# A change to a kernel

A Trainium2 kernel in raw Bass. Each change is traced through the code before it is run; then its result is given, and at the end why.

## The inputs

From the reference program:

~~~python
kernel_name = 'mk_flamingo_gated_d2_seqx_r8_62fad8'
~~~

The reference program's inputs, by name, type and shape:

~~~text
x: float32 [128, 64, 128]
ctx_1024: float32 [128, 64, 128]
mask_BxS2_bf0: bool [128, 64]
g_xattn: float32 [2]
g_ffn: float32 [2]
L0_xattn_Wq: float32 [128, 128]
L0_xattn_bq: float32 [128]
L0_xattn_Wk: float32 [128, 128]
L0_xattn_bk: float32 [128]
L0_xattn_Wv: float32 [128, 128]
L0_xattn_bv: float32 [128]
L0_xattn_Wo: float32 [128, 128]
L0_xattn_bo: float32 [128]
L0_ffn_W1: float32 [8, 128, 512]
L0_ffn_b1: float32 [8, 512]
L0_ffn_W2: float32 [8, 512, 128]
L0_ffn_b2: float32 [8, 128]
L0_ffn_Wr: float32 [128, 8]
L0_ffn_br: float32 [8]
L1_xattn_Wq: float32 [128, 128]
L1_xattn_bq: float32 [128]
L1_xattn_Wk: float32 [128, 128]
L1_xattn_bk: float32 [128]
L1_xattn_Wv: float32 [128, 128]
L1_xattn_bv: float32 [128]
L1_xattn_Wo: float32 [128, 128]
L1_xattn_bo: float32 [128]
L1_ffn_sim_matrix: float32 [128, 16]
L1_ffn_gates: float32 [16]
L1_ffn_q_proj: float32 [16, 128, 128]
L1_ffn_k_proj: float32 [16, 128, 128]
L1_ffn_v_proj: float32 [16, 128, 128]
L1_ffn_o_proj: float32 [16, 128, 128]
~~~

## The kernel

This version passes the check below. Parts that the changes do not touch are left out, as marked.

~~~python
from contextlib import ExitStack
import numpy as np
import concourse.bass as bass
from concourse import mybir
ALU = mybir.AluOpType
ACT = mybir.ActivationFunctionType
AX_X = mybir.AxisListType.X
F32 = mybir.dt.float32
F32R = mybir.dt.float32r
BF16 = mybir.dt.bfloat16
I32 = mybir.dt.int32
U32 = mybir.dt.uint32
U8 = mybir.dt.uint8
P = 128
SEQS, LEN, D = 128, 64, 128
N = SEQS * LEN
HEADS, HD = 16, 8
UNIT = 256
# ... lines 19 to 39 left out
    def wait(self):
        self.eng.wait_ge(self.sem, self.unit * self.per_unit + self.n)
# ... lines 42 to 48 left out
def flamingo(nc, a, out):
    ctx = ExitStack()
    with ctx:
# ... lines 52 to 64 left out
        earlier = sb("earlier", [P, P], BF16)
# ... lines 66 to 163 left out
        x3 = [sb(f"x3{b}", [P, 2, D]) for b in range(2)]
# ... lines 165 to 180 left out
        qkv = [sb(f"qkv{t}", [P, 3, D]) for t in range(2)]
# ... lines 182 to 190 left out
        pbT = sb("pbT", [P, UNIT])
# ... lines 192 to 197 left out
        m0 = bank("m0")
# ... lines 199 to 201 left out
        po = bank("po")
        part_bank = ((s_bank[0], s_bank[1], po), (s_bank[2], s_bank[3], tb))
        names = ("vec_ln", "pool_ln", "rstd_ready", "xn_ready", "residual_ready",
                 "xc_in_psum", "xcT_ready", "qk_in_psum", "qk_ready", "v_in_psum", "v_ready", "scores_in_psum",
                 "vec_max", "scores_ready", "exp_ready", "probT_in_psum", "probT_ready", "pv_in_psum",
                 "vec_rden", "heads_ready", "oT_in_psum", "oT_ready", "y_in_psum", "x_mid_ready", "pad_row_ready",
                 "pool_pad", "vec_ln2", "pool_ln2", "rstd2_ready", "xn2_ready", "x1T_in_psum", "x1T_ready",
# ... lines 209 to 218 left out
        dense_used = [sem(f"dense_used_{t}") for t in range(2)]
# ... lines 220 to 223 left out
        fnames = ("nrm_steps", "nrm_ready", "gate_steps", "gate_logits", "wexp_ready", "w_ready",
                  "hn_lo_ready", "oh_lo_ready", "qk1_in_psum", "qk1_ready", "s1_in_psum",
                  "s1_ready", "p1_ready", "vec_s1", "vec_p1", "pn_ready", "pT_in_psum", "pT_ready", "o1_in_psum",
                  "o1_ready", "osum_ready", "res_ready")
# ... lines 228 to 238 left out
        def exists(unit):
            return not isinstance(unit, int) or 0 <= unit < UNITS
        def wait(eng, semaphore, count):
            if not isinstance(count, int) or count > 0:
                eng.wait_ge(semaphore, count)
# ... lines 244 to 342 left out
        def _(g):
# ... lines 344 to 423 left out
            def residual(layer, v, par):
                q = s[layer]
                g.wait_ge(x_loaded[layer][par], (8 + 8 * layer) * (v - par + 2))
                wait(g, q["x_mid_ready"], v - 1)
# ... lines 428 to 463 left out
            def body1(u, par):
# ... lines 465 to 478 left out
                if exists(w):
                    g.wait_ge(q["x1T_ready"], w + 1)
                    g.tensor_tensor(hn_lo[:, :], hnT[:, :], hn_hi[:, :], ALU.subtract)\
                        .then_inc(f["hn_lo_ready"], 1)
                if exists(u - 2):
                    g.wait_ge(f["o1_ready"], u - 1)
# ... lines 485 to 488 left out
                def add(into, cols, part, before, k):
                    g.wait_ge(dense_used[1], part + k + 1)
# ... lines 491 to 496 left out
                if exists(w):
                    for k in range(1, E1):
                        add(qkv[1][:, :, :].rearrange("p c n -> p (c n)"), 3 * D, *tokens_part(w), k)
# ... lines 500 to 502 left out
        def _(act):
# ... lines 504 to 507 left out
            def copy_xcT(q, v):
                if exists(v):
                    act.wait_ge(q["xc_in_psum"], v + 1)
                    wait(act, q["v_in_psum"], v)
                    act.activation(xT[:, :], m0[:, 0:256], ACT.Copy)
                    act.activation(cT[:, :, :, :], bcast(m0[:, 256:512].rearrange("p (s k) -> p s k", s=4), 2, 2),
                                   ACT.Copy).then_inc(q["xcT_ready"], 1)
            def copy_v(q, v, par):
                if exists(v):
                    act.wait_ge(q["v_in_psum"], v + 1)
                    wait(act, q["pv_in_psum"], 4 * v - 4)
                    for half in range(2):
                        rows = slice(64 * half, 64 * half + 64)
                        ins = act.activation(
                            vb[par][rows, :, :, half, 0:HD],
                            m0[rows, :].rearrange("p (s r h d) -> p s r h d", s=4, r=8, h=2)[:, :, :, half, :],
                            ACT.Copy)
                    ins.then_inc(q["v_ready"], 1)
            def exp_quad(q, v, j):
                if exists(v):
                    act.wait_ge(q["scores_ready"], 4 * v + j + 1)
                    act.activation(prob[j][:, :, :, :], prob[j][:, :, :, :], ACT.Exp, scale=SCALE)\
                        .then_inc(q["exp_ready"], 1)
# ... lines 531 to 548 left out
            def copy_pT(q, u, j):
                if exists(u):
                    act.wait_ge(q["probT_in_psum"], 4 * u + j + 1)
                    wait(act, q["pv_in_psum"], 4 * u + j - 1)
                    act.activation(pT[j % 2][:, :, :, :], tb[:, :].rearrange("p (r t n) -> p r t n", r=2, t=2),
                                   ACT.Copy).then_inc(q["probT_ready"], 1)
            def copy_oT(q, u):
                if exists(u):
                    act.wait_ge(q["oT_in_psum"], u + 1)
                    wait(act, q["y_in_psum"], u)
                    act.activation(oT[:, :, :], m0[:, 0:256].rearrange("p (t n) -> p t n", t=2), ACT.Copy)\
                        .then_inc(q["oT_ready"], 1)
            def body0(u, par):
                q = s[0]
                copy_pT(q, u, 0)
                copy_oT(q, u - 1)
                exp_quad(q, u + 1, 0)
                apply_norm(0, u + 2, par)
                copy_pT(q, u, 1)
                if exists(u - 2):
                    act.wait_ge(q["logits_ready"], u - 1)
                    act.activation(ex[:, :, 0:E0], lg[:, :, 0:E0], ACT.Exp).then_inc(q["exp8_ready"], 1)
                copy_xcT(q, u + 2)
                exp_quad(q, u + 1, 1)
                copy_pT(q, u, 2)
                apply_second_norm(0, u - 1, lambda t: xr[1 - par][:, t, 0:D], lambda t: xr[1 - par][:, t, D:2 * D])
                exp_quad(q, u + 1, 2)
                copy_pT(q, u, 3)
                if exists(u - 1):
                    act.wait_ge(q["x1T_in_psum"], u)
                    act.activation(x1T[:, :, :], m0[:, 0:256].rearrange("p (t n) -> p t n", t=2), ACT.Copy)\
                        .then_inc(q["x1T_ready"], 1)
                copy_v(q, u + 2, par)
                exp_quad(q, u + 1, 3)
            units(act, body0)
            def slot(sl, n, par, rnd):
                if slot_exists(sl):
                    act.wait_ge(b["hT_in_psum"], sl + 1)
                    act.activation(hT[par][:, :], tb[:, :], ACT.Copy).then_inc(b["hT_ready"], 1)
                if slot_exists(sl + 3):
                    act.wait_ge(b["xT_in_psum"], sl + 4)
                    act.activation(xsT[1 - par][:, :], m0[:, 0:P], ACT.Copy).then_inc(b["xT_ready"], 1)
                if slot_exists(sl + 2):
                    act.wait_ge(b["h_ready"], sl + 3)
                    act.activation(hb[par][:, :], hb[par][:, :], ACT.Gelu).then_inc(b["gelu_ready"], 1)
            slots(act, slot)
            def body1(u, par):
                q = s[1]
                w = u - 2
                copy_pT(q, u, 0)
# ... lines 599 to 616 stand in the diff
                if exists(u - 1):
# ... lines 618 to 624 stand in the diff
                    act.activation(ohT[:, :], m0[:, 0:256], ACT.Copy).then_inc(f["o1_ready"], 1)
                copy_v(q, u + 2, par)
                exp_quad(q, u + 1, 3)
                if exists(u - 1):
                    act.wait_ge(q["logits_ready"], u)
                    act.activation(ex[:, :, :], lg[:, :, :], ACT.Exp).then_inc(f["wexp_ready"], 1)
                def scale(src, cols, weight, before, k, into):
                    if k > 0:
                        wait(act, dense_added, before + max(k - 2, 0))
                        into = scaled[k % 2][:, cols]
                    return act.activation(into, src, ACT.Copy, scale=weight)
                if exists(w):
                    part, before = outputs_part(w)
                    if not exists(u - 1):
                        act.wait_ge(f["res_ready"], w)
                    for k in range(4):
                        act.wait_ge(dense_filled[1], part + k + 1)
                        for e in range(4):
                            cols = slice(D * e, D * e + D)
                            ins = scale(part_bank[1][k % 3][:, cols], cols, wg[par][:, 1, 4 * k + e:4 * k + e + 1],
                                        before, k, osum[:, e, :])
                        ins.then_inc(dense_used[1], 1)
                if exists(u - 1):
                    part, before = tokens_part(u - 1)
                    act.wait_ge(f["w_ready"], u)
                    for k in range(E1):
                        act.wait_ge(dense_filled[1], part + k + 1)
                        scale(part_bank[1][(4 + k) % 3][:, 0:3 * D], slice(0, 3 * D), wg[1 - par][:, 1, k:k + 1], before, k,
                              qkv[1][:, :, :].rearrange("p c n -> p (c n)")).then_inc(dense_used[1], 1)
                if isinstance(u, int) and u < 0:
                    for c in (2 * u + 4, 2 * u + 5):
                        act.wait_ge(stage_loaded[c % 2], 64 * (c // 2 + 1))
                        act.activation(proj_hi[:, 4 * c:4 * c + 4, :, :].rearrange("p e c n -> p (e c n)"),
                                       stage[c % 2][:, :, :, :].rearrange("p e c n -> p (e c n)"), ACT.Copy)\
                            .then_inc(upper_ready, 1)
            units(act, body1)
        @block.vector
        def _(v):
            v.wait_ge(setup["consts"], 1)
            v.wait_ge(load["attn"], 16 * 8)
            v.wait_ge(load["small"], 16 * 15)
# ... lines 666 to 702 left out
            def second_stats(layer, u, x):
                q = s[layer]
                v.wait_ge(q["x_mid_ready"], u + 1)
                wait(v, q["xn2_ready"], u)
                if layer == 1:
                    wait(v, f["nrm_ready"], u)
                apart(v)
                stats(q["vec_ln2"], u, x, st6b, mvb)
            def shift_quad(q, w, j):
                if exists(w):
                    v.wait_ge(q["scores_in_psum"], 4 * w + j + 1)
                    step = Steps(v, q["vec_max"], w * QUADS + j, 1)
                    sc = s_bank[j][:, :].rearrange("p (a k) -> p a k", k=LEN)
                    step(v.tensor_reduce(mx[:, j, :], sc, AX_X, ALU.max))
                    wait(v, q["probT_in_psum"], 4 * w - 3 + j)
                    v.scalar_tensor_tensor(out=prob[j][:, :, :, :].rearrange("p r t k -> p (r t) k"), in0=sc,
                                           scalar=MASKED, in1=bcast(mx[:, j, :], LEN, 2),
                                           op0=ALU.max, op1=ALU.subtract).then_inc(q["scores_ready"], 1)
            def copy_qk(layer, w):
                q = s[layer]
                if exists(w):
# ... lines 724 to 726 left out
                    v.scalar_tensor_tensor(out=kx[:, :, :], in0=bcast(m1[:, 256:512], 4, 1),
                                           scalar=bcol[:, 2 * layer + 1:2 * layer + 2],
                                           in1=bcast(head_of[:, :], UNIT, 2), op0=ALU.add, op1=ALU.mult)\
                        .then_inc(q["qk_ready"], 1)
# ... lines 731 to 739 left out
            def add_residual(layer, u, par, dst):
                q = s[layer]
                v.wait_ge(q["y_in_psum"], u + 1)
                v.wait_ge(q["residual_ready"], u + 1)
                v.scalar_tensor_tensor(out=dst, in0=m1[:, 0:256].rearrange("p (t n) -> p t n", t=2),
                                       scalar=tg[:, layer:layer + 1], in1=xb[par][:, :, :],
                                       op0=ALU.mult, op1=ALU.add).then_inc(q["x_mid_ready"], 1)
# ... lines 747 to 792 left out
            def body0(u, par):
                q = s[0]
                first_stats(0, u + 2, par)
                shift_quad(q, u + 1, 0)
# ... lines 797 to 799 left out
                shift_quad(q, u + 1, 1)
                if exists(u - 1):
                    wait(v, scattered[1 - par], 16 * (u - 2 + par))
                    add_residual(0, u - 1, 1 - par, xr[1 - par][:, :, 0:D])
                    second_stats(0, u - 1, xr[1 - par])
                router_rank(u - 2)
                shift_quad(q, u + 1, 2)
                router_place(u - 2, par)
                copy_qk(0, u + 2)
                shift_quad(q, u + 1, 3)
# ... lines 810 to 875 left out
                                                 scalar=rnrm[:, t:t + 1], in1=sgate[:, :],
                                                 op0=ALU.mult, op1=ALU.subtract)
                ins.then_inc(f["gate_logits"], 1)
            def gate_top(u, step):
                v.wait_ge(f["gate_logits"], u + 1)
                apart(v)
                for t in range(2):
                    step.free(v.max(top[:, t, :], lg[:, t, :]))
                step.free(v.tensor_scalar(gm[:, :, :], lg[:, :, :], 0.0, None, ALU.is_gt))
            def gate_index(step):
                step.wait()
                apart(v)
                for t in range(2):
                    step.free(v.max_index(topi[:, t, :], top[:, t, :], lg[:, t, :]))
                step.free(v.tensor_scalar(idle[:, :], top[:, :, 0], 0.0, None, ALU.is_le))
                step.free(v.tensor_scalar(gtop[:, :], top[:, :, 0], 0.0, None, ALU.max))
            def gate_shift(step):
                step.wait()
                v.scalar_tensor_tensor(out=lg[:, :, :], in0=lg[:, :, :], scalar=0.0, in1=bcast(gtop[:, :], E1, 2),
                                       op0=ALU.max, op1=ALU.subtract).then_inc(s[1]["logits_ready"], 1)
                for k in range(2):
                    step.free(v.tensor_tensor(fb[:, k, :, :], iota[:, :, :],
                                              topi[:, :, k:k + 1].broadcast_to([P, 2, E1]), ALU.is_equal))
            def gate_mask(step):
                step.wait()
                step(v.tensor_tensor(fb[:, 0, :, :], fb[:, 0, :, :], fb[:, 1, :, :], ALU.add))
                step(v.tensor_tensor(fb[:, 0, :, :], fb[:, 0, :, :], bcast(idle[:, :], E1, 2), ALU.mult))
                step.free(v.tensor_tensor(gm[:, :, :], gm[:, :, :], fb[:, 0, :, :], ALU.add))
            def gate_softmax(u, step, w):
                v.wait_ge(f["wexp_ready"], u + 1)
                if not exists(u + 2):
                    wait(v, dense_used[1], 20 * (u - 1))
                step.wait()
                step(v.tensor_tensor(w[:, :, :], ex[:, :, :], gm[:, :, :], ALU.mult))
                step(v.tensor_reduce(den[:, :], w[:, :, :], AX_X, ALU.add))
                step(v.reciprocal(gate[:, :], den[:, :]))
                step.end()
                v.tensor_tensor(w[:, :, :], w[:, :, :], bcast(gate[:, :], E1, 2), ALU.mult)\
                    .then_inc(f["w_ready"], 1)
            def body1(u, par):
                q = s[1]
# ... lines 917 to 936 stand in the diff
                    step = Steps(v, f["vec_p1"], w, 2)
# ... lines 938 to 944 stand in the diff
                if exists(u - 1):
                    gate_norm(u - 1, gates)
                    gate_logits(u - 1, gates)
                    gate_top(u - 1, gates)
                normalise(q, u)
                if exists(u - 1):
                    gate_index(gates)
                for k in range(4):
                    if exists(u - 1):
                        if k == 0:
                            gate_shift(gates)
                        if k == 1:
                            gate_mask(gates)
                        if k == 2:
                            gate_softmax(u - 1, gates, wg[1 - par])
                    if exists(w):
                        part, _ = outputs_part(w)
                        v.wait_ge(dense_filled[0], part + k + 1)
                        v.tensor_tensor(outs[:, 4 * k:4 * k + 4, :],
                                        part_bank[0][k % 3][:, :].rearrange("p (e n) -> p e n", e=4),
                                        bcast(wg[par][:, 0, 4 * k:4 * k + 4], D, 2), ALU.mult)\
                            .then_inc(dense_used[0], 1)
                if exists(u - 1):
                    v.wait_ge(f["w_ready"], u)
                for k in range(E1):
                    if exists(u - 1):
                        part, _ = tokens_part(u - 1)
                        v.wait_ge(dense_filled[0], part + k + 1)
                        acc = qkv[0][:, :, :].rearrange("p c n -> p (c n)")
                        if k == 0:
                            v.tensor_scalar(acc, part_bank[0][4 % 3][:, 0:3 * D], wg[1 - par][:, 0, 0:1], None, ALU.mult)\
                                .then_inc(dense_used[0], 1)
                        else:
                            v.wait_ge(dense_used[0], part + k)
                            v.scalar_tensor_tensor(out=acc, in0=part_bank[0][(4 + k) % 3][:, 0:3 * D],
                                                   scalar=wg[1 - par][:, 0, k:k + 1], in1=acc,
                                                   op0=ALU.mult, op1=ALU.add).then_inc(dense_used[0], 1)
                    if exists(w):
                        if k in (2, 5):
                            half = slice(64 * (k // 5), 64 * (k // 5) + 64)
                            v.wait_ge(dense_used[0], outputs_part(w)[0] + 4)
# ... lines 986 to 991 left out
                        if k == 10:
                            v.wait_ge(f["osum_ready"], 3 * w + 3)
                            wait(v, out_sem[par], 8 * (w - par))
                            v.scalar_tensor_tensor(out=res[par][:, :, :], in0=oall[:, :, :],
                                                   scalar=tg[:, 3:4], in1=x3[par][:, :, :],
                                                   op0=ALU.mult, op1=ALU.add).then_inc(f["res_ready"], 1)
                if isinstance(u, int) and u < 0:
                    for c in (2 * u + 4, 2 * u + 5):
                        v.wait_ge(upper_ready, c + 1)
                        rows = slice(4 * c, 4 * c + 4)
                        v.tensor_tensor(proj_lo[:, rows, :, :].rearrange("p e c n -> p (e c n)"),
                                        stage[c % 2][:, :, :, :].rearrange("p e c n -> p (e c n)"),
                                        proj_hi[:, rows, :, :].rearrange("p e c n -> p (e c n)"), ALU.subtract)\
                            .then_inc(split_done, 1)
            units(v, body1)
        @block.tensor
        def _(pe):
            pe.wait_ge(setup["consts"], 1)
            pe.wait_ge(load["attn"], 16 * 8)
            pe.wait_ge(load["small"], 16 * 15)
            for k in range(4):
                ins = pe.transpose(s_bank[k][:, 0:P], wraw[:, k, :], ident[:, :])
            ins.then_inc(setup["tensor"], 1)
            pe.wait_ge(setup["vec_done"], 2)
            for l in range(2):
                pe.matmul(m1[:, P * l:P * l + P], bvb[:, l, :], wo[l][:, :], start=True, stop=True)
            pe.matmul(m1[:, 256:256 + E1], onesf[:, :], simq[:, :], start=True, stop=True)\
                .then_inc(setup["tensor"], 1)
            pe.wait_ge(setup["vec_done"], 10)
            def since(*users):
                for unit, semaphore, count in users:
                    if exists(unit):
                        pe.wait_ge(semaphore, count)
                        return
            def transpose_in(layer, v, par):
                q = s[layer]
                if exists(v):
                    since((v - 3, q["oT_ready"], v - 2), (v - 1, q["v_ready"], v))
                    pe.wait_ge(ctx_loaded[layer][par], 8 * (v - par + 2))
                    pe.wait_ge(q["xn_ready"], v + 1)
                    for t in range(2):
                        pe.transpose(m0[:, P * t:P * t + P], xn[:, t, :], ident[:, :])
                    for t in range(2):
                        ins = pe.transpose(m0[:, P * (2 + t):P * (3 + t)], cin[par][:, t, :], ident[:, :])
                    ins.then_inc(q["xc_in_psum"], 1)
            def queries_keys(layer, v):
                q = s[layer]
                if exists(v):
                    if layer == 0:
# ... lines 1041 to 1047 stand in the diff
                        .then_inc(q["qk_in_psum"], 1)
            def values(layer, v):
                q = s[layer]
                if exists(v):
                    if layer == 1:
                        since((v - 4, f["o1_ready"], v - 3), (v - 3, q["x1T_ready"], v - 2),
                              (v, q["xcT_ready"], v + 1))
                    else:
                        since((v - 3, q["x1T_ready"], v - 2), (v, q["xcT_ready"], v + 1))
                    for seq in range(4):
                        ins = pe.matmul(m0[:, P * seq:P * seq + P], cT[:, seq, :, :].rearrange("c a k -> c (a k)"),
                                        wv[layer][:, :], start=True, stop=True)
                    ins.then_inc(q["v_in_psum"], 1)
            def scores(layer, v, par, j):
                q = s[layer]
                if exists(v):
                    if j == 0:
                        pe.wait_ge(q["qk_ready"], v + 1)
                        if layer == 1:
                            pe.wait_ge(q["pad_row_ready"], v + 1)
                    if layer == 1 and j % 2 == 0:
                        wait(pe, dense_used[j // 2], 20 * v - 44)
                    wait(pe, q["scores_ready"], 4 * v - 3 + j)
                    if layer == 0:
                        mask, rows = mask_chunk, LEN
                    else:
                        mask, rows = mask_causal[par], LEN + 2
                    pe.matmul(s_bank[j][:, :], mask_rows[0:rows, :, :], mask[0:rows, :, :], start=True, stop=False,
                              skip_group_check=True)
                    quad = slice(32 * j, 32 * j + 32)
                    for seq in range(4):
                        t, half = divmod(seq, 2)
                        own = slice(LEN * seq, LEN * seq + LEN)
                        ins = pe.matmul(s_bank[j][64 * half:64 * half + 64, UNIT * t:UNIT * t + UNIT], qT[quad, own],
                                        kx[quad, :, own], start=False, stop=True, skip_group_check=True)
                    ins.then_inc(q["scores_in_psum"], 1)
            def transpose_probs(q, u, j):
                if exists(u):
                    pe.wait_ge(q["exp_ready"], 4 * u + j + 1)
                    wait(pe, q["probT_ready"], 4 * u + j)
                    if j == 0 and q is s[1]:
                        wait(pe, dense_used[1], 20 * u - 26)
                    for t in range(2):
                        for r in range(2):
                            col = P * (2 * t + r)
                            ins = pe.transpose(tb[:, col:col + P], prob[j][:, t, 2 * r:2 * r + 2, :], ident[:, :])
                    ins.then_inc(q["probT_in_psum"], 1)
            def weigh_values(q, u, par, j):
                if exists(u):
                    pe.wait_ge(q["probT_ready"], 4 * u + j + 1)
# ... lines 1098 to 1103 stand in the diff
                        for r in range(2):
                            col = 2 * VW * (8 * t + 2 * j + r)
                            ins = pe.matmul(po[64 * half:64 * half + 64, col:col + 2 * VW],
                                            pT[j % 2][:, t, r, 64 * half:64 * half + 64],
                                            vb[par][:, seq, 2 * j + r, :, :].rearrange("p h c -> p (h c)"),
                                            start=True, stop=True, skip_group_check=True)
                    ins.then_inc(q["pv_in_psum"], 1)
            def transpose_heads(layer, u):
                q = s[layer]
                if exists(u):
                    if layer == 0:
                        since((u + 2, q["v_ready"], u + 3), (u - 1, q["x1T_ready"], u))
                    else:
                        since((u + 2, q["v_ready"], u + 3), (u - 2, f["o1_ready"], u - 1))
                    pe.wait_ge(q["heads_ready"], u + 1)
                    for t in range(2):
                        ins = pe.transpose(m0[:, P * t:P * t + P], on[:, t, :], ident[:, :])
                    ins.then_inc(q["oT_in_psum"], 1)
            def output(layer, u):
                q = s[layer]
                if exists(u):
# ... lines 1125 to 1131 stand in the diff
                    ins.then_inc(q["y_in_psum"], 1)
            def normed_transpose(layer, w, src):
                q = s[layer]
                if exists(w):
                    since((w + 3, q["xcT_ready"], w + 4), (w, q["oT_ready"], w + 1))
                    pe.wait_ge(q["xn2_ready"], w + 1)
                    for t in range(2):
                        ins = pe.transpose(m0[:, P * t:P * t + P], src(t), ident[:, :])
                    ins.then_inc(q["x1T_in_psum"], 1)
            def router_logits(w):
                q = s[0]
                if exists(w):
                    since((w + 3, q["qk_ready"], w + 4), (w - 1, route["rank_steps"], 6 * w))
                    pe.wait_ge(q["x1T_ready"], w + 1)
                    for t in range(2):
                        ins = pe.matmul(m1[:, E0 * t:E0 * t + E0], x1T[:, t, :], wr[:, :], start=True, stop=True)
                    ins.then_inc(q["logits_in_psum"], 1)
            def router_rank(w):
                if exists(w):
                    since((w + 1, s[0]["x_mid_ready"], w + 2))
                    pe.wait_ge(route["onehot_ready"], 2 * w + 2)
                    for t in range(2):
                        pe.matmul(m1[:, E0 * t:E0 * t + E0], earlier[:, :], onehot[:, t, :], start=True, stop=False)
                        ins = pe.matmul(m1[:, E0 * t:E0 * t + E0], onesb[:, :], seen[:, t, :], start=False, stop=True)
                    ins.then_inc(route["rank_in_psum"], 1)
            def body0(u, par):
                q = s[0]
                scores(0, u + 1, 1 - par, 0)
                transpose_probs(q, u, 0)
                router_logits(u - 2)
                transpose_heads(0, u - 1)
                scores(0, u + 1, 1 - par, 1)
                transpose_probs(q, u, 1)
                weigh_values(q, u, par, 0)
                output(0, u - 1)
                transpose_in(0, u + 2, par)
                scores(0, u + 1, 1 - par, 2)
                router_rank(u - 2)
                transpose_probs(q, u, 2)
                weigh_values(q, u, par, 1)
                scores(0, u + 1, 1 - par, 3)
                queries_keys(0, u + 2)
                transpose_probs(q, u, 3)
                weigh_values(q, u, par, 2)
                normed_transpose(0, u - 1, lambda t: xr[1 - par][:, t, D:2 * D])
                weigh_values(q, u, par, 3)
# ... lines 1178 to 1181 left out
            pe.matmul(m1[:, 64:65], earlier[:, :], onesb[:, 0:1], start=True, stop=True)\
                .then_inc(routed["count_in_psum"], 1)
            pe.wait_ge(routed["table"], 2)
            pe.wait_ge(load["moe"], 16 * 4)
            def expert_of(sl):
                return pe.value_load(slot_e[0:1, bass.ds(sl, 1)], min_val=0, max_val=E0 - 1)
            def slot(sl, n, par, rnd):
                if slot_exists(sl):
                    wait(pe, b["hT_ready"], sl)
                    pe.wait_ge(b["gelu_ready"], sl + 1)
                    for j in range(FJ):
                        ins = pe.transpose(tb[:, P * j:P * j + P], hb[par][:, P * j:P * j + P], ident[:, :])
                    ins.then_inc(b["hT_in_psum"], 1)
                if slot_exists(sl + 2):
                    e = expert_of(sl + 2)
                    wait(pe, b["h_ready"], sl + 1)
                    pe.wait_ge(b["xT_ready"], sl + 3)
                    pe.matmul(s_bank[par][:, :], xsT[par][:, :], w1[:, bass.ds(e * F0, F0)], start=True, stop=True)\
                        .then_inc(b["h_in_psum"], 1)
                if slot_exists(sl + 3):
                    nx = (n + 3) % RING0
                    pe.wait_ge(slot_loaded[nx], 16 * (rnd + (n + 3) // RING0 + 1))
                    pe.transpose(m0[:, 0:P], xs[nx][:, D:2 * D], ident[:, :]).then_inc(b["xT_in_psum"], 1)
                if slot_exists(sl):
                    e = expert_of(sl)
                    wait(pe, b["vec_y"], sl)
                    pe.wait_ge(b["hT_ready"], sl + 1)
                    for j in range(FJ):
                        ins = pe.matmul(po[:, 0:D], hT[par][:, P * j:P * j + P],
                                        w2[:, bass.ds((e * FJ + j) * D, D)], start=(j == 0), stop=(j == FJ - 1))
                    ins.then_inc(b["y_in_psum"], 1)
            slots(pe, slot)
            pe.wait_ge(b["y_ready"], SLOTS)
            def expert_parts(bank, cols, at, hi, lo, of):
                tile = slice(P * at, P * at + P)
                pe.matmul(bank[:, 0:cols], hi[:, tile], of(proj_hi), start=True, stop=False)
                pe.matmul(bank[:, 0:cols], hi[:, tile], of(proj_lo), start=False, stop=False)
                return pe.matmul(bank[:, 0:cols], lo[:, tile], of(proj_hi), start=False, stop=True)
            def body1(u, par):
                q = s[1]
                w = u - 2
# ... lines 1223 to 1230 stand in the diff
                    for c in range(2):
                        for t in range(2):
# ... lines 1233 to 1240 stand in the diff
                    for t in range(2):
                        for half in range(2):
                            seq = slice(LEN * (2 * t + half), LEN * (2 * t + half) + LEN)
# ... lines 1244 to 1269 stand in the diff
                    else:
                        wait(pe, dense_used[0], tokens_part(u - 2)[0] + E1)
                    pe.wait_ge(q["x1T_ready"], u)
                    for t in range(2):
# ... lines 1274 to 1286 stand in the diff
                if exists(u + 1) and (exists(w) or exists(u - 1)):
                    pe.wait_ge(q["scores_ready"], 4 * u + 8)
                def part_bank_is_free(t, n, part):
                    if n - 3 >= (0 if exists(w) else 4):
                        pe.wait_ge(dense_used[t], part - 2)
                    elif not exists(u + 1) and n < 3:
                        pe.wait_ge(dense_used[t], part - n)
                    if n == 2:
                        since((u, q["heads_ready"], u + 1))
                if exists(w):
                    part, _ = outputs_part(w)
                    pe.wait_ge(f["oh_lo_ready"], w + 1)
                    for k in range(4):
                        for t in range(2):
                            part_bank_is_free(t, k, part + k)
                            expert_parts(part_bank[t][k % 3], 4 * D, t, oh_hi, oh_lo,
                                         lambda p: p[:, 4 * k:4 * k + 4, 3, :]).then_inc(dense_filled[t], 1)
                if exists(u - 1):
                    part, _ = tokens_part(u - 1)
                    pe.wait_ge(f["hn_lo_ready"], u)
                    if not exists(w):
                        pe.wait_ge(split_done, E1 // 4)
                        since((u, q["heads_ready"], u + 1))
                    for k in range(E1):
                        for t in range(2):
                            part_bank_is_free(t, 4 + k, part + k)
                            expert_parts(part_bank[t][(4 + k) % 3], 3 * D, t, hn_hi, hn_lo,
                                         lambda p: p[:, k, 0:3, :]).then_inc(dense_filled[t], 1)
            units(pe, body1)
def kernel(**inputs):
    import numpy as _np
    import concourse.bacc as _bacc
    from concourse import mybir as _mybir
    from concourse.bass_utils import run_bass_kernel_spmd as _run
    nc = _bacc.Bacc("TRN2", target_bir_lowering=False, num_devices=1)
    arrays, args = {}, {}
    for name in inputs:
        x = _np.ascontiguousarray(inputs[name])
        if name in ("x", "ctx_1024"):
            x = x.reshape(-1, x.shape[-1])
        arrays[f"in_{name}"] = x
# ... lines 1328 to 1333 left out
~~~

## The check

Each version is built for the chip and then run in the instruction-level simulator with its race detector on. The run must end, and the outputs must be finite and agree with the reference within bounds. A version can fail by a data race, a semaphore race, a deadlock, NaN or inf, wrong values, a read of memory that it has not written, or a refusal by the build. The simulator fills memory that was never written with NaN and refuses most reads of bytes that still belong to an earlier tile.

## Change 1, to the kernel above

~~~diff
--- before.py
+++ after.py
@@ -599,18 +599,19 @@
                 copy_oT(q, u - 1)
                 exp_quad(q, u + 1, 0)
                 apply_norm(1, u + 2, par)
+                copy_pT(q, u, 1)
+                copy_xcT(q, u + 2)
+                exp_quad(q, u + 1, 1)
+                copy_pT(q, u, 2)
                 if exists(w):
                     act.wait_ge(f["s1_ready"], w + 1)
                     for half in range(2):
                         rows = slice(64 * half, 64 * half + 64)
                         ins = act.activation(pbd[rows, :, half, :], sd[rows, :, :], ACT.Exp, scale=SCALE_H)
                     ins.then_inc(f["p1_ready"], 1)
-                copy_pT(q, u, 1)
-                copy_xcT(q, u + 2)
-                exp_quad(q, u + 1, 1)
-                copy_pT(q, u, 2)
+                exp_quad(q, u + 1, 2)
                 apply_second_norm(1, u - 1, lambda t: x3[1 - par][:, t, :], lambda t: hn[:, t, :])
-                exp_quad(q, u + 1, 2)
+                copy_pT(q, u, 3)
                 if exists(w):
                     act.wait_ge(f["pT_in_psum"], w + 1)
                     act.activation(pbT[:, :], tb[:, 0:256], ACT.Copy).then_inc(f["pT_ready"], 1)
@@ -618,7 +619,6 @@
                     act.wait_ge(q["x1T_in_psum"], u)
                     act.activation(hn_hi[:, :], m0[:, 0:256], ACT.Copy)
                     act.activation(hnT[:, :], m0[:, 0:256], ACT.Copy).then_inc(q["x1T_ready"], 1)
-                copy_pT(q, u, 3)
                 if exists(w):
                     act.wait_ge(f["o1_in_psum"], w + 1)
                     act.activation(oh_hi[:, :], m0[:, 0:256], ACT.Copy)
@@ -917,20 +917,22 @@
                 w = u - 2
                 first_stats(1, u + 2, par)
                 shift_quad(q, u + 1, 0)
+                shift_quad(q, u + 1, 1)
+                if exists(u - 1):
+                    add_residual(1, u - 1, 1 - par, x3[1 - par][:, :, :])
+                    second_stats(1, u - 1, x3[1 - par])
                 if exists(w):
                     v.wait_ge(f["qk1_in_psum"], w + 1)
                     v.tensor_copy(qkT[:, :, :], m1[:, :].rearrange("p (a n) -> p a n", a=2))\
                         .then_inc(f["qk1_ready"], 1)
+                shift_quad(q, u + 1, 2)
+                if exists(w):
                     v.wait_ge(f["s1_in_psum"], w + 1)
                     sc = m1[:, 0:2 * LEN].rearrange("p (t k) -> p t k", t=2)
                     step = Steps(v, f["vec_s1"], w, 1)
                     step(v.tensor_reduce(smx[:, :], sc, AX_X, ALU.max))
                     v.tensor_tensor(sd[:, :, :], sc, bcast(smx[:, :], LEN, 2), ALU.subtract)\
                         .then_inc(f["s1_ready"], 1)
-                shift_quad(q, u + 1, 1)
-                if exists(u - 1):
-                    add_residual(1, u - 1, 1 - par, x3[1 - par][:, :, :])
-                    second_stats(1, u - 1, x3[1 - par])
                 if exists(w):
                     v.wait_ge(f["p1_ready"], w + 1)
                     pb = pbd[:, :, :, :].rearrange("p t h k -> p t (h k)")
@@ -938,7 +940,6 @@
                     step(v.tensor_reduce(srs[:, :], pb, AX_X, ALU.add))
                     step(v.reciprocal(srs[:, :], srs[:, :]))
                     v.tensor_tensor(pb, pb, bcast(srs[:, :], P, 2), ALU.mult).then_inc(f["pn_ready"], 1)
-                shift_quad(q, u + 1, 2)
                 copy_qk(1, u + 2)
                 shift_quad(q, u + 1, 3)
                 gates = Steps(v, f["gate_steps"], u - 1, GATE)
@@ -1041,7 +1042,8 @@
                         since((v - 4, route["rank_steps"], 6 * (v - 4) + 2), (v - 3, q["x_mid_ready"], v - 2),
                               (v - 1, q["qk_ready"], v))
                     else:
-                        since((v - 3, q["x_mid_ready"], v - 2), (v - 1, q["qk_ready"], v))
+                        since((v - 4, f["s1_ready"], v - 3), (v - 3, q["x_mid_ready"], v - 2),
+                              (v - 1, q["qk_ready"], v))
                     pe.wait_ge(q["xcT_ready"], v + 1)
                     pe.matmul(m1[:, 0:256], wq[layer][:, :], xT[:, :], start=True, stop=True)
                     pe.matmul(m1[:, 256:512], wk[layer][:, :], cT[:, :, 0, :], start=True, stop=True)\
@@ -1098,6 +1100,8 @@
                     if j == 0:
                         pe.wait_ge(q["v_ready"], u + 1)
                         wait(pe, q["heads_ready"], u)
+                        if q is s[1]:
+                            wait(pe, dense_used[0], 20 * u - 26)
                     apart(pe)
                     for seq in range(4):
                         t, half = divmod(seq, 2)
@@ -1125,7 +1129,7 @@
                     if layer == 0:
                         since((u - 1, route["router_steps"], 5 * (u - 1) + 1), (u + 2, q["qk_ready"], u + 3))
                     else:
-                        since((u - 1, f["s1_ready"], u), (u + 2, q["qk_ready"], u + 3))
+                        since((u + 2, q["qk_ready"], u + 3), (u - 2, f["s1_ready"], u - 1))
                     pe.wait_ge(q["oT_ready"], u + 1)
                     for t in range(2):
                         ins = pe.matmul(m1[:, P * t:P * t + P], oT[:, t, :], wo[layer][:, :], start=True, stop=True)
@@ -1223,8 +1227,14 @@
                 scores(1, u + 1, 1 - par, 0)
                 transpose_probs(q, u, 0)
                 transpose_heads(1, u - 1)
-                if exists(w):
-                    since((u + 1, q["qk_ready"], u + 2), (u - 2, q["x_mid_ready"], u - 1))
+                scores(1, u + 1, 1 - par, 1)
+                transpose_probs(q, u, 1)
+                weigh_values(q, u, par, 0)
+                output(1, u - 1)
+                transpose_in(1, u + 2, par)
+                scores(1, u + 1, 1 - par, 2)
+                if exists(w):
+                    since((u - 1, q["x_mid_ready"], u), (u - 3, f["s1_ready"], u - 2))
                     part, before = tokens_part(w)
                     pe.wait_ge(dense_used[0], part + E1)
                     pe.wait_ge(dense_added, before + E1 - 1)
@@ -1233,8 +1243,8 @@
                             col = UNIT * c + P * t
                             ins = pe.transpose(m1[:, col:col + P], qkv[t][:, c, :], ident[:, :])
                     ins.then_inc(f["qk1_in_psum"], 1)
-                scores(1, u + 1, 1 - par, 1)
-                transpose_probs(q, u, 1)
+                transpose_probs(q, u, 2)
+                weigh_values(q, u, par, 1)
                 if exists(w):
                     pe.wait_ge(f["qk1_ready"], w + 1)
                     apart(pe)
@@ -1244,26 +1254,26 @@
                             ins = pe.matmul(m1[64 * half:64 * half + 64, LEN * t:LEN * t + LEN], qkT[:, 0, seq],
                                             qkT[:, 1, seq], start=True, stop=True, skip_group_check=True)
                     ins.then_inc(f["s1_in_psum"], 1)
-                transpose_in(1, u + 2, par)
-                weigh_values(q, u, par, 0)
-                output(1, u - 1)
-                scores(1, u + 1, 1 - par, 2)
-                transpose_probs(q, u, 2)
-                weigh_values(q, u, par, 1)
                 scores(1, u + 1, 1 - par, 3)
+                queries_keys(1, u + 2)
+                transpose_probs(q, u, 3)
+                weigh_values(q, u, par, 2)
                 if exists(w):
                     if exists(u):
-                        pe.wait_ge(q["probT_ready"], 4 * u + 3)
+                        pe.wait_ge(q["probT_ready"], 4 * u + 4)
                     pe.wait_ge(f["pn_ready"], w + 1)
                     for t in range(2):
                         ins = pe.transpose(tb[:, P * t:P * t + P], pbd[:, t, :, :], ident[:, :])
                     ins.then_inc(f["pT_in_psum"], 1)
-                queries_keys(1, u + 2)
                 normed_transpose(1, u - 1, lambda t: hn[:, t, :])
-                weigh_values(q, u, par, 2)
-                if exists(w):
+                weigh_values(q, u, par, 3)
+                if exists(w):
+                    since((u - 1, q["x1T_ready"], u), (w - 1, f["o1_ready"], w))
                     pe.wait_ge(f["pT_ready"], w + 1)
-                transpose_probs(q, u, 3)
+                    for t in range(2):
+                        ins = pe.matmul(m0[:, P * t:P * t + P], qkv[t][:, 2, :], pbT[:, P * t:P * t + P],
+                                        start=True, stop=True)
+                    ins.then_inc(f["o1_in_psum"], 1)
                 if exists(u - 1):
                     if exists(u + 1):
                         pe.wait_ge(q["scores_ready"], 4 * u + 5)
@@ -1274,13 +1284,6 @@
                         ins = pe.matmul(s_bank[0][:, E1 * t:E1 * t + E1], hnT[:, P * t:P * t + P], simn[:, :],
                                         start=True, stop=True)
                     ins.then_inc(q["logits_in_psum"], 1)
-                if exists(w):
-                    since((u - 1, q["x1T_ready"], u), (w - 1, f["o1_ready"], w))
-                    for t in range(2):
-                        ins = pe.matmul(m0[:, P * t:P * t + P], qkv[t][:, 2, :], pbT[:, P * t:P * t + P],
-                                        start=True, stop=True)
-                    ins.then_inc(f["o1_in_psum"], 1)
-                weigh_values(q, u, par, 3)
                 values(1, u + 2)
                 if exists(u - 1):
                     pe.wait_ge(f["gate_logits"], u)
~~~

### Trace

1. Hunks in order.
   - ACT body1: the `p1` exp (`pbd`, `p1_ready`) moves after `copy_pT(u,2)`, and `copy_pT(u,3)` moves before the `pbT` copy (bank `tb`).
   - DVE: `add_residual`/`second_stats` (`m1`, `x3`) now precede `qk1`; `s1` and `p1` follow shift 2.
   - `queries_keys(1)`: adds `s1_ready` user (`m1`).
   - `weigh_values`: new `dense_used[0] >= 20u-26` (`po`).
   - `output(1)`: new user order for `m1`.
   - PE body1: `qk1`, `s1`, `pT`, `o1` blocks move (`m1`, `tb`, `m0`), with new counts.

2. Bank `m1`. PE order is now output(u-1), qk1(w), s1(w), queries_keys(u+2), with w = u-2.
   - Output at u=10 takes `(u + 2, q["qk_ready"], u + 3)` with argument 9: `qk_ready >= 12`, unit 11, copied in DVE body 9. At u=31 unit 32 is absent, so `s1_ready >= 29`: unit 28, s1 of body 30, the last m1 user. At u=32 it is 30, unit 29 of body 31. Closed.
   - qk1 at u=10 waits `x_mid_ready >= 10`, unit 9, this body's residual. At u=33 unit 32 is absent: `s1_ready >= 31`, unit 30 of body 32. Closed.
   - s1 waits `qk1_ready >= w+1`. queries_keys(12) waits `s1_ready >= 9`, unit 8 = w. At u=1, v=3 falls to `x_mid_ready >= 1`; at u=0, to `qk_ready >= 2`. Each is the previous user.

3. Bank `po` is `part_bank[0][2]`. Did weigh 0 rely on the old earlier qk1 wait? At u=31, `scores(1,32,...)` does not exist, so its `dense_used[0]` wait vanishes, and qk1's now comes later. Tokens start at body 1 (16), later bodies add 20, so before body u the total is 20u-24. Bank index 2 is last used at `(4+k)%3==2`, k=13, two parts from the end: 20u-26. The new wait gives 594 at u=31, exactly that part. Closed.

4. Bank `tb`. The pbd transpose follows tprobs 3 and waits `probT_ready, 4 * u + 4`, which is `copy_pT(u,3)`. At u=32 no tprobs exist; qk1's `dense_added, before + E1 - 1` already waits for the Pool adds, and each add waits `dense_used[1], part + k + 1`, covering body 31's tb reads. Dense part n=2 overwrites tb only after the PE has passed `pT_ready >= w+1`. Closed.

5. Bank `m0`: heads, transpose_in, normed, o1, values. o1 waits `x1T_ready >= u`; at u=33 it waits `o1_ready >= 31`. values(u+2) waits `o1_ready >= u-1`, equal to w+1. transpose_heads at u=31 has `o1_ready >= 29`, unit 28 of body 30. o1 reads `qkv[t][:, 2, :]`; the next writers wait `dense_filled`, incremented by later matmuls, and the Trainium skill states that matmuls complete in program order.

6. Cycle search, body u=10.
   - DVE shifts 0 and 1 need scores and tprobs 0, 1; PE reaches both using ACT pT0 and older exps. Output needs `oT_ready`, ACT's second item. Residual follows.
   - PE qk1 needs that residual, already reachable. tprobs 2 needs pT1, behind exp 0 and the norm. s1 needs DVE qk1, placed before shift 2. Shift 2 needs scores 2 and tprobs 2, both before s1 on PE.
   - ACT p1 needs DVE s1; pT2, xcT and exp 1 ahead of it are satisfied. DVE p1 waits only on that exp.
   - PE queries_keys needs xcT and s1; tprobs 3 needs pT2. ACT exp 2 needs shift 2. pT3 needs tprobs 3, and the PE transpose of pbd then needs pT3 and pn. ACT pbT, x1T, o1 match PE's pT, normed, o1.
   - DVE shift 3 needs scores 3 and tprobs 3; logits follow o1, and gate work starts after shift 3.
   No cycle appears in the printed lines. The lines of Pool around `residual` are left out; its printed hn_lo wait on x1T keeps the x1T-before-o1 order.

7. SBUF reuse. Could `pbd` be rewritten early? ACT passed `pT_in_psum >= w` a body earlier. `sd`: DVE passed `p1_ready >= w`. `qkT`: DVE passed `s1_in_psum >= w`. `pT[1]` at quad 3: `pv_in_psum >= 4u+2`, so weigh 1 is done. `x3[1-par]`: the former reader at k=10 lies two units back, in DVE body u-1; its result is released through `res_ready`, and the write is a later DVE instruction reached after waits on newer PE work. `kx`: scores 3 precedes queries_keys on PE, and copy_qk waits its increment. `vb[par]`: copy_v waits `pv_in_psum >= 4u+4`.

8. Names and legality. `step` is rebuilt as `Steps` in the s1 and p1 DVE blocks; `sc` stays inside the s1 block; `part, before` is set in the moved qk1 block. Operands, shapes and engines are those of the moved instructions. No allocation grows.

9. Forecast: the riskiest new access is weigh 0 into `po` at u=31, closed by `wait(pe, dense_used[0], 20 * u - 26)`; next is m1 at the tail, closed by the fallback `s1_ready` counts. No fault follows from the printed lines, so a pass is expected, with residual doubt from the omitted Pool lines.

Verdict before the run: it passes the check (chance of passing: 87 in 100).

### Result

The version passed the check.

## Why change 1 passed

A near version failed with a data race:

~~~text
PsumBankConflict: PSUM bank conflict (core 0): PE WRITE(po) and the earlier DVE READ(po) both use PSUM bank 7, partitions 0-31, and nothing orders them: the earlier instruction is DVE instruction #3676 and engine PE is only synchronized with DVE instructions through #3675.
[cut]
~~~

From that version to this one:

~~~diff
--- before.py
+++ after.py
@@ -1101,4 +1101,6 @@
                         pe.wait_ge(q["v_ready"], u + 1)
                         wait(pe, q["heads_ready"], u)
+                        if q is s[1]:
+                            wait(pe, dense_used[0], 20 * u - 26)
                     apart(pe)
                     for seq in range(4):
~~~

The easiest place to break was `weigh_values(q, 31, par, 0)`, which writes `po`, also `part_bank[0][2]`. The Vector engine reads that bank for token part k=13. `dense_used[0]` stands at 20u-24 before body u, and k=13 is two increments earlier, so 20u-26 (594 at u=31) covers that read.

In middle bodies `scores(1, u + 1, ...)` already waits for `20 * v - 44`, which is 20u-24. Unit 32 does not exist, so body 31 loses that wait. Before the change, the qk1 block's `pe.wait_ge(dense_used[0], part + E1)` stood ahead of weigh 0 and covered it. The change moved that block behind weigh 0 and added `wait(pe, dense_used[0], 20 * u - 26)`.

The near version lacks only this line, and the message names PE WRITE(po) against DVE READ(po) in bank 7. In body 30 the last `part_bank_is_free` (n=19) proves parts only through n=16, and n=17 is k=13. That fits "synchronized ... through #3675" and the unordered read #3676. The mapping of these ids to parts, and to body 31, is likely: the message prints neither.

The deciding rule, ordering two engines on one PSUM bank and quadrant, is in the message and the Trainium skill's PSUM page.

On a chip. No chip run of this version is shown, and a pass in the simulator leaves that open.

The trace in hindsight. The forecast was right. Step 3 decided it: it noticed that the `scores` wait vanishes at u=31 and that qk1's wait now comes later, then matched 20u-26 to k=13. Recounted: 16 + 20(u-2) = 20u-24 before body u, less 2 gives 594 at u=31. Step 6 rested on left-out Pool lines around `residual`; the pass settles that doubt for the simulator only. The near run confirms that without the added line nothing else orders the `po` read.

To carry over. When a block carrying a semaphore wait is moved behind a write to a shared PSUM bank, check the tail units, where the neighbouring block's equivalent wait disappears, and count the last reader of exactly that bank.
